# A change to a kernel

A Trainium2 kernel in raw Bass. Each change is traced through the code before it is run; then its result is given, and at the end why.

## The inputs

From the reference program:

~~~python
kernel_name = 'mk_gnn_ffn_d2_gnn_r16_51b405'
~~~

The reference program's inputs, by name, type and shape:

~~~text
x: float32 [6250, 256]
src: int32 [100000]
dst: int32 [100000]
L0_gnn_W1: float32 [256, 256]
L0_gnn_W2: float32 [256, 256]
L0_gnn_b: float32 [256]
L0_ffn_attention_mask: float32 [8, 1, 1, 256]
L0_ffn_wr: float32 [256, 1]
L0_ffn_br: float32 [1]
L0_ffn_w1: float32 [256, 1024]
L0_ffn_b1: float32 [1024]
L0_ffn_w2: float32 [1024, 256]
L0_ffn_b2: float32 [256]
L1_gnn_W: float32 [256, 256]
L1_gnn_att_src: float32 [8, 32]
L1_gnn_att_dst: float32 [8, 32]
L1_gnn_bias: float32 [256]
L1_gnn_W_res: float32 [256, 256]
L1_gnn_ln1_g: float32 [256]
L1_gnn_ln1_b: float32 [256]
L1_gnn_ln2_g: float32 [256]
L1_gnn_ln2_b: float32 [256]
L1_gnn_ffn_w1: float32 [256, 1024]
L1_gnn_ffn_b1: float32 [1024]
L1_gnn_ffn_w2: float32 [1024, 256]
L1_gnn_ffn_b2: float32 [256]
L1_ffn_Wr: float32 [256, 8]
L1_ffn_br: float32 [8]
L1_ffn_W1: float32 [8, 256, 256]
L1_ffn_b1: float32 [8, 256]
L1_ffn_g1: float32 [8, 256]
L1_ffn_be1: float32 [8, 256]
L1_ffn_m1: float32 [8, 256]
L1_ffn_v1: float32 [8, 256]
L1_ffn_W2: float32 [8, 256, 256]
L1_ffn_b2: float32 [8, 256]
L1_ffn_g2: float32 [8, 256]
L1_ffn_be2: float32 [8, 256]
L1_ffn_m2: float32 [8, 256]
L1_ffn_v2: float32 [8, 256]
L1_ffn_Wo: float32 [8, 256, 256]
L1_ffn_bo: float32 [8, 256]
~~~

## The kernel

This version passes the check below. Parts that the changes do not touch are left out, as marked.

~~~python
from collections import namedtuple
from contextlib import ExitStack
import numpy as np
import concourse.bass as bass
from concourse import mybir
F32 = mybir.dt.float32
F32R = mybir.dt.float32r
BF16 = mybir.dt.bfloat16
I32 = mybir.dt.int32
U32 = mybir.dt.uint32
ALU = mybir.AluOpType
ACT = mybir.ActivationFunctionType
AX = mybir.AxisListType
P = 128
# ... lines 15 to 26 left out
Q = 32
# ... lines 28 to 37 left out
RU = 7
RP = 6
RW = 5
RV = 4
RN = 4
KB = 16
GROUPS = [list(range(4 * g, min(4 * g + 4, NT))) for g in range(13)]
SGROUPS = GROUPS[:11] + [[44, 45], [46, 47, 48]]
HALVES = [tiles[i:i + 2] for tiles in SGROUPS for i in (0, 2) if tiles[i:i + 2]]
NSUM = 22
LGROUPS = [[0, 1], [2, 3, 4]] + [list(range(4 * g + 1, 4 * g + 5)) for g in range(1, 12)]
LHALVES = [tiles[i:i + 2] for tiles in LGROUPS for i in (0, 2) if tiles[i:i + 2]]
LGROUP_OF = [g for g, tiles in enumerate(LGROUPS) for _ in tiles]
# ... lines 51 to 57 stand in the diff
RA = 10
RO = 2
RG = 4
RH = 4
RL = 4
EARLY, BESIDE, POOLED = 3, 5, 11
UE = 9
NE = 4 * UE
NFW = 10
# ... lines 67 to 80 left out
    def wait_ge(self, sem, value):
        if self.seen.get(id(sem), 0) < value:
            self.seen[id(sem)] = value
            self.eng.wait_ge(sem, value)
# ... lines 85 to 99 left out
        ins = pe.matmul(ps, lhs(p), rhs(q), start=(first and i == 0), stop=(last and i == 2), skip_group_check=True)
# ... lines 101 to 236 left out
def prep_act(nc, c, b, S, A):
# ... lines 238 to 253 left out
        ins = a.activation(c.ACC[:, k, :], c.X[:, k, :], ACT.Square, bias=b.NM[:, k:k + 1], accum_out=b.SSQ[:, k:k + 1])
# ... lines 255 to 258 left out
    for j in range(UE):
        a.wait_ge(S.ol_t, j + 1)
        a.copy(b.OLT[:, 512 * j:512 * j + 512], c.PB[(1, 5, 6, 7)[j % 4]][:, :]).then_inc(S.ol_out, 1)
    a.wait_ge(S.w_t, 1)
    a.copy(b.Wt[:, 0, :], c.PB[2][:, 0:D])
    a.copy(b.Wt[:, 1, :], c.PB[3][:, 0:D]).then_inc(S.w_t_out, 1)
    a.wait_ge(S.wa_mm, 1)
    a.copy(b.WAf[:, :, :].rearrange("p k n -> p (k n)"), c.PB[4][:, 0:32]).then_inc(S.wa, 1)
# ... lines 267 to 296 left out
        to, of = (x[:, :].rearrange("w (i r) -> w i r", i=3)[:, :, P * i:P * i + P] for x in (b.DRB, b.DRF))
# ... lines 298 to 304 left out
    pe, PB = nc.tensor, c.PB
# ... lines 306 to 344 left out
def prep_dve(nc, c, b, S):
    v, PB = nc.vector, c.PB
    on = Awaited(v)
# ... lines 348 to 359 left out
    own.done(v.tensor_scalar(b.RW[:, :], b.it32[:, P:P + 1], Q - 1, None, ALU.bitwise_and))
# ... lines 361 to 445 left out
    own.done(v.tensor_scalar(b.D2[:, :, :], b.D2[:, :, :], float(Q) - 0.5, None, ALU.is_lt))
    v.tensor_scalar(b.DQ[:, :], b.DQ[:, :], float(Q - 1) + 0.5, None, ALU.is_gt)
# ... lines 448 to 459 left out
    S = named(nc, c, "prep", "dve iota eps src_in dst_in ol hist deg degroot summed mean squares std scale table table_a tab0_out "
                           "w_in ident w_t w_t_out atb wa_mm wa wa_lo wa_out rows_in row_num row_rel row_out zeros zero_out early_in ol_t ol_out parts look ab hi ahead scaled flag")
# ... lines 462 to 468 left out
def general_targets(nc, c, b, G, A):
    dst = b.WIN[:, :, :].rearrange("p a b -> p (a b)")[:, 0:NG]
# ... lines 471 to 486 left out
def general_first_dve_tile(v, c, b, G, t):
    v.tensor_scalar(b.OR[:, 0, :, :].rearrange("p a n -> p (a n)"), c.iotaf[:, :], b.RL[:, 0:1], None,
                    ALU.is_equal).then_inc(G.onehot, 1)
# ... lines 490 to 493 left out
    v.tensor_scalar(b.RL[:, 0:1], b.RL[:, 0:1], float(-P), None, ALU.add)
def general_first_pe_tile(pe, c, b, G):
    pe.wait_ge(G.onehot, 1)
    pe.matmul(c.PB[0][:, 0:257], b.OR[:, 0, :, :].rearrange("p a n -> p (a n)"), b.G[:, 0, 0, :], start=True,
              stop=True).then_inc(G.sum, 1)
def general_first(nc, c, b, G, A):
# ... lines 500 to 505 left out
    with nc.Fori(0, NG) as g:
        general_source_pool(nc.gpsimd, c, b, G, g, b.G[:, 0, 0, 0:256], c.tab0)
        v.tensor_copy(b.RL[:, 0:1], dst[:, bass.ds(g, 1)])
        nc.all_engine_barrier()
        with nc.Fori(0, NT) as t:
# ... lines 511 to 513 left out
            nc.gpsimd.sem_clear(G.onehot)
# ... lines 515 to 518 left out
def pick_views(b):
    flat, at = b.G[:, :, :, :].rearrange("p a b c -> p (a b c)"), 0
    q = Bag()
    def part(n):
        nonlocal at
        at += n
        return flat[:, at - n:at]
# ... lines 526 to 538 left out
    PB = c.PB
# ... lines 540 to 557 left out
    v.tensor_scalar(q.CJ, q.WK, q.NONE, None, ALU.is_ge, ALU.add, accum_out=q.CN).then_inc(S.part, 1)
# ... lines 559 to 592 left out
    PB = c.PB
# ... lines 594 to 602 left out
def first_plan(fast, pieces):
# ... lines 604 to 611 left out
    def units():
        waiting = []
        for u in range(NS):
            if u % 2 == 0:
                plan.append(("edges", u // 2))
            n, at = divmod(u - SPLIT0, SPLITS)
            if 0 <= n < NPIECE and at in SPLIT_STEPS:
                plan.append((SPLIT_STEPS[at], n))
# ... lines 620 to 622 left out
            if u % 6 == 5 or u == NS - 1:
                plan.append(("evac", u // 6))
# ... lines 625 to 637 left out
    def dense(g, h):
# ... lines 639 to 642 left out
        plan.append(("turn_rows", h))
        wsum(h)
        yield 0
        for z in range(8 * nh + 2):
            flush()
            hh, m = divmod(z, 8)
            if z < 8 * nh:
                plan.append(("hidden", h + hh, m))
# ... lines 651 to 655 left out
            if hh < nh - 1 and m == 6:
                plan.append(("turn_rows", h + hh + 1))
# ... lines 658 to 701 left out
def first_work(tok, _):
    step, *x = tok
    out = []
    def add(engine, what, us, needs, gives=None, lag=0.0, **more):
        out.append(Work(engine, what, us, lag, tuple(n for n in needs if n), what if gives is None else gives, **more))
    if step == "edges":
# ... lines 708 to 712 left out
        if fetched:
            add("SP", tok, 0.45, [u > UE + 1 and ("onehot", u + 1)], gives=("fetch", u), lag=3.0)
        add("DVE", tok, 1.65 if split else 0.28, [split and ("fetch", u - 1), split and ("edges", UE - 1),
                                                   u + 2 >= RH and ("edges", u + 2 - RH)],
            gives=("onehot", u + 2))
        add("PE", tok, 0.85, [*(("gather", p) for p in late), u >= 2 and ("onehot", u),
                              u % 3 == 0 and u >= 6 and ("evac", u // 3 - 2)], lag=LATE)
    elif step == "evac":
# ... lines 721 to 724 left out
        add("DVE", tok, 0.3 * len(TW[t]), [t and ("tile", t - 1)])
    elif step == "tile":
        t, = x
        add("PE", tok, 0.25 * len(TW[t]), [("shift", t), ("evac", TW[t][-1]), t and ("sums", t - 1)], lag=LATE)
        add("ACT", ("sums", t), 0.55, [tok])
    elif step == "inputs":
        k, = x
        add("DVE", tok, 1.95, [("sums", k), k >= 2 and ("turn_uv", k - 2)])
    elif step == "turn_uv":
        k, = x
        add("PE", tok, 0.43, [("inputs", k)], lag=LATE, bank=2, frees=("uv_lo", k), known=(("product", k - 1),) if k else ())
# ... lines 736 to 739 left out
    elif step == "product":
        k, = x
        add("PE", tok, 1.4, [("uv_lo", k), k == 0 and ("onehot", UE + NFW + 2)], lag=LATE, bank=4 + k % 2, frees=("embed", k))
# ... lines 743 to 765 left out
    elif step == "rows":
        h, = x
        g = next(g for g, tiles in enumerate(SGROUPS) if HALVES[h][0] in tiles)
        add("DVE", tok, 0.43 * len(HALVES[h]), [("mom_c", g), h and ("turn_rows", h - 1), h and ("added", h - 1),
                                                h and ("wsum", min(h, NSUM) - 1)])
    elif step == "turn_rows":
        h, = x
        add("PE", tok, 0.22 * len(HALVES[h]), [("rows", h)], lag=LATE, bank=2, frees=("rows_lo", h),
            known=(("hidden", h - 2, 7),) if h >= 2 else ())
        add("ACT", ("rows_hi", h), 0.59, [tok, h >= 2 and ("hidden", h - 2, 7)])
        add("DVE", ("added", h), 0.43 * len(HALVES[h]), [("rows", h), *(("token", k) for k in HALVES[h] if h >= NSUM)])
        add("DVE", ("rows_lo", h), 0.69, [("rows_hi", h), h >= 2 and ("hidden", h - 2, 7)])
# ... lines 778 to 780 left out
    elif step == "hidden":
        h, m = x
        late = half_step(h, m, 2)
        add("PE", tok, 0.36 * len(HALVES[h]), [("rows_lo", h)], lag=LATE, bank=4 + m % 2, frees=("gelu", h, m),
            known=(("ht_lo", *late),) if late else ())
    elif step == "gelu":
        h, m = x
        late, read = half_step(h, m, 2), half_step(h, m, 3)
        add("ACT", tok, 0.48, [("hidden", h, m), late and ("ht_lo", *late)], table="gelu")
# ... lines 790 to 839 left out
        ins = po.tensor_scalar(c.ACC[:, k, :], c.ACC[:, k, :], c.WSEL[:, k:k + 1], None, ALU.mult)
    own.done(ins)
    for k in tiles:
        ins = po.tensor_tensor(c.X[:, k, :], c.X[:, k, :], c.ACC[:, k, :], ALU.add)
# ... lines 844 to 872 left out
        ins = v.tensor_scalar(b.OS[:, i, :], c.iotaf[:, :], c.NODE[:, w:w + 1], float(-P * t), ALU.subtract, ALU.is_equal)
# ... lines 874 to 887 left out
def both_kinds(graph, kinds):
    s = yield
    need, turn = next(graph), 0
    while need is not None or kinds:
# ... lines 892 to 894 left out
        if need is not None and need <= s and (turn == 0 or not kinds):
            need = next(graph, None)
            turn = 1
            s = yield True
        elif kinds:
            turn = 0
# ... lines 901 to 913 left out
    b.G = c.GE
# ... lines 915 to 917 left out
    b.WIN = sb("WIN", [P, RW, 257])
# ... lines 919 to 928 left out
    b.RL = sb("RL", [P, 2])
# ... lines 930 to 954 left out
    on = Awaited(sp)
# ... lines 956 to 987 left out
        to, cols = c.WE2[part][:, :, :].bitcast(F32), slice(512 * part, 512 * part + 512)
# ... lines 989 to 1003 left out
    on = Awaited(po)
# ... lines 1005 to 1010 left out
    on = Awaited(po)
# ... lines 1012 to 1020 left out
def pair_ready(on, c, S, s):
    turn, n = divmod(s - 2 * UE, RU)
    if turn == 0 and n < AHEADP:
        on.wait_ge(c.ahead, 32 * AHEADP)
    else:
        on.wait_ge(pair_in(S, s), 32 * (turn + (n >= AHEADP)))
def first_pe(nc, c, b, S, plan, pieces, fast):
    pe, PB = nc.tensor, c.PB
    on = Awaited(pe)
    free = {}
    chosen = pick_views(b)
    for step, *x in plan["PE"]:
        if step == "edges":
# ... lines 1034 to 1038 left out
            on.wait_ge(S.onehot, u + 1)
            if first and w >= 2:
                on.wait_ge(S.evac, w - 1)
            for q in range(4):
                rows = early_rows(c, 4 * u + q) if u < UE else b.G[:, (2 * (u - UE) + q // 2) % RU, q % 2, :]
                ins = pe.matmul(PB[w % 2][Q * q:Q * q + Q, 0:257], b.OR[:, u % RH, q, :], rows,
                                start=first, stop=last)
            ins.then_inc(S.edge_mm, 1)
        elif step == "tile":
            t, = x
            on.wait_ge(S.shift, t + 1)
            on.wait_ge(S.evac, TW[t][-1] + 1)
            if t:
                on.wait_ge(S.sums, t)
            for i, w in enumerate(TW[t]):
                ins = pe.matmul(PB[3][:, 0:257], b.OS[:, i, :], b.WIN[:, w % RW, :], start=(i == 0),
                                stop=(w == TW[t][-1]))
            ins.then_inc(S.tile_mm, 1)
        elif step == "turn_uv":
            k, = x
            on.wait_ge(S.uv, k + 1)
            if 2 in free:
                on.wait_ge(*free[2])
# ... lines 1062 to 1065 left out
            free[2] = (S.uv_lo, k + 1)
        elif step == "product":
# ... lines 1068 to 1071 left out
            if bank in free:
                on.wait_ge(*free[bank])
# ... lines 1074 to 1078 left out
            free[bank] = (S.et, k + 1)
        elif step == "turn_rows":
# ... lines 1081 to 1083 left out
            if 2 in free:
                on.wait_ge(*free[2])
# ... lines 1086 to 1090 left out
            free[2] = (S.rows_lo, h + 1)
        elif step == "hidden":
# ... lines 1093 to 1095 left out
            if bank in free:
                on.wait_ge(*free[bank])
# ... lines 1098 to 1102 left out
            free[bank] = (S.gelu, q + 1)
# ... lines 1104 to 1113 left out
        elif step == "pick":
            n, = x
            if n == 0 and fast:
                on.wait_ge(S.evac, NW)
                on.wait_ge(S.sums, NT)
            pick_pe(pe, on, c, chosen, S, n)
def first_dve(nc, c, b, S, plan, pieces, fast):
    v, PB = nc.vector, c.PB
    on = Awaited(v)
    own = Own(v, S.dve)
    ACC, X = c.ACC, c.X
    chosen, sums = pick_views(b), 0
    def onehot(u):
# ... lines 1127 to 1130 left out
        one_hots(v, c, b.OR[:, u % RH, :, :], u).then_inc(S.onehot, 1)
# ... lines 1132 to 1136 left out
    if fast:
        v.memset(b.G[:, :, :, 256:257], 1.0)
        onehot(0)
        onehot(1)
# ... lines 1141 to 1144 left out
    for step, *x in plan["DVE"]:
# ... lines 1146 to 1149 left out
        elif step == "edges":
# ... lines 1151 to 1154 left out
            onehot(u + 2)
# ... lines 1156 to 1160 left out
        elif step == "inputs":
            k, = x
            f = b.UV[:, k % 2, 1, :]
            if fast:
                on.wait_ge(S.sums, k + 1)
# ... lines 1166 to 1237 left out
        elif step == "wsum":
            h, = x
            sums = h + 1
# ... lines 1241 to 1249 left out
        elif step == "token":
# ... lines 1251 to 1255 left out
            on.wait_ge(S.wsum, sums)
# ... lines 1257 to 1298 left out
def first_act(nc, c, b, S, plan):
    a, PB = nc.scalar, c.PB
    on = Awaited(a)
    on.wait_ge(S.consts, 80)
    for step, *x in plan["ACT"]:
        if step == "piece_hi":
# ... lines 1305 to 1308 left out
            a.copy(b.FWs[:, 1, :].bitcast(F32R), b.FWs[:, 0, :]).then_inc(S.piece_hi, 1)
        elif step == "evac":
# ... lines 1311 to 1314 left out
            a.copy(b.WIN[:, w % RW, :], PB[w % 2][:, 0:257]).then_inc(S.evac, 1)
        elif step == "sums":
            t, = x
            on.wait_ge(S.tile_mm, t + 1)
            a.copy(b.CNT[:, t:t + 1], PB[3][:, 256:257])
            a.copy(c.ACC[:, t, :], PB[3][:, 0:256]).then_inc(S.sums, 1)
        elif step == "uv_hi":
# ... lines 1322 to 1325 left out
            a.copy(b.UVr[0][:, :], PB[2][:, :]).then_inc(S.uv_hi, 1)
# ... lines 1327 to 1344 left out
        elif step == "rows_hi":
# ... lines 1346 to 1350 left out
            a.copy(halved(b.YT[0][:, r, :], n), halved(PB[2][:, :], n)).then_inc(S.rows_hi, 1)
# ... lines 1352 to 1359 left out
        elif step == "ht_hi":
# ... lines 1361 to 1365 left out
            a.copy(b.HT[0][:, q % 3, 0:n], b.TF[:, q % 2, 0:n]).then_inc(S.ht_hi, 1)
def first_layer(nc, c, A):
# ... lines 1368 to 1371 left out
    S = named(nc, c, "l1", "dve consts w_in0 w_in1 w_lo pair_in0 pair_in1 pair_in2 pair_in3 pair_in4 pair_in5 pair_in6 edge_mm onehot evac shift tile_mm sums uv uv_t uv_hi uv_lo "
                           "uv_mm et emb ssq length var std rows rows_t rows_hi rows_lo wsum hid gelu ht_hi ht_lo "
                           "out_mm taken part total piece_in piece_hi piece_lo piece_out selected pool xvar xstd we_in")
    G = named(nc, c, "l1g", "row onehot sum")
# ... lines 1376 to 1422 left out
def attend_plan():
    plan = [("rows", 0), ("turn_rows", 0)]
    for g, tiles in enumerate(GROUPS):
# ... lines 1426 to 1431 left out
        for i, k in enumerate(tiles):
            plan.append(("products", g, i, k))
            if i == 0 and g + 1 < len(GROUPS):
                plan.append(("turn_rows", g + 1))
# ... lines 1436 to 1483 left out
    on = Awaited(po)
# ... lines 1485 to 1496 left out
def attend_pe(nc, c, b, S, plan):
    pe, PB = nc.tensor, c.PB
    on = Awaited(pe)
    for step, *x in plan:
        if step == "turn_rows":
# ... lines 1502 to 1526 left out
def attend_act(nc, c, b, S, A, plan):
    a, PB = nc.scalar, c.PB
    on = Awaited(a)
# ... lines 1530 to 1532 left out
    for step, *x in plan:
# ... lines 1534 to 1537 left out
        elif step == "turn_rows":
            g, = x
            r, n = g % 2, P * len(GROUPS[g])
            for k in range(2):
# ... lines 1542 to 1549 left out
                a.copy(b.ZT[0][:, r, k, 0:n], b.TZ[:, k, 0:n]).then_inc(S.z_hi, 1)
        elif step == "products":
            g, i, k = x
            on.wait_ge(S.prod, k + 1)
            a.copy(c.ACC[:, k, :], PB[2 + k % 3][:, 0:256]).then_inc(S.h_out, 1)
            a.copy(b.AD[:, k, :], PB[2 + k % 3][:, 256:272]).then_inc(S.a_out, 1)
# ... lines 1556 to 1561 left out
    a.copy(b.NDS[:, :, 0:16], b.ND[:, :, :]).then_inc(S.nd_exp, 1)
# ... lines 1563 to 1567 left out
def attend_dve(nc, c, b, S, plan):
    v, PB = nc.vector, c.PB
    on = Awaited(v)
    own = Own(v, S.dve)
    ACC, X = c.ACC, c.X
    for step, *x in plan:
# ... lines 1574 to 1602 left out
        elif step == "turn_rows":
# ... lines 1604 to 1647 left out
    S = named(nc, c, "att", "dve pool bias_in updated gw_in var std rows z_t z_out z_hi z_lo prod "
                            "bias xd_out h_out a_out res res_out0 res_out1 res_out2 res_out3 tab1_out top top_mm em ns nd nd_exp nd_lo nd_out head_in")
# ... lines 1650 to 1652 left out
    attend_pe(nc, c, b, S, plan)
    attend_act(nc, c, b, S, A, plan)
    attend_dve(nc, c, b, S, plan)
    nc.gpsimd.wait_ge(S.tab1_out, 16 * 14)
    c.nd_out = S.nd_out
    nc.all_engine_barrier()
    st.close()
def nd_in(S, r):
# ... lines 1661 to 1666 stand in the diff
    return 16 * sum(quarters_of(i) for i in range(w + 1))
def sum_in(S, t):
    return (S.sum_in0, S.sum_in1)[t % 2]
def last_unit(w):
    return min(3 * w + 2, NJ - 1)
def slot_in(S, t):
    return (S.self_in0, S.self_in1, S.self_in2, S.self_in3)[t % 4]
def x_slot(t):
    return (t + 3) % RX
# ... lines 1676 to 1679 left out
def edge_stream(fast):
# ... lines 1681 to 1696 left out
    for tok in (("row", 0), ("window", 0), ("row", 1), ("window", 1), ("fetch_self", 0),
                ("fetch_self", 1), ("residual", 0), ("residual", 1)):
        put(tok, 0.0)
    for j in range(2):
        put(("onehot", j), 0.0)
    put(("rowhot", 0), 0.0)
    put(("row", RO), 0.0)
    put(("rowhot", 1), 0.0)
# ... lines 1705 to 1707 left out
    for i in range(NJ + 1):
        if i == 2:
            put(("constants",), 0.0)
        if i < NJ:
            if i % 3 == 0 and i // 3 + 2 < NW:
                put(("window", i // 3 + 2), 0.0)
            put(("weight", i), 0.4)
            put(("weigh", i), 1.2)
            if i + 2 < NJ:
                put(("onehot", i + 2), 0.2)
                put(("rowhot", i + 2), 0.5)
# ... lines 1719 to 1728 left out
        if i:
            put(("sum", i - 1), 1.8)
            if i % 3 == 0 or i == NJ:
                w = (i - 1) // 3
                put(("evac", w), 0.3)
# ... lines 1734 to 1745 left out
def node_stream(g):
# ... lines 1747 to 1758 left out
    yield ("turn_rows", h), 1.8, (("rows_lo", h),)
    yield ("pause", g), 1.4, ()
    for z in range(8 * nh + 1):
        hh, m = divmod(z, 8)
        if z < 8 * nh:
            yield ("hidden", h + hh, m), 0.8, (("ht_lo", h + hh, m),)
# ... lines 1765 to 1770 left out
        if hh == 0 and nh == 2 and m == 5:
            yield ("turn_rows", h + 1), 0.5, (("rows_lo", h + 1),)
# ... lines 1773 to 1784 left out
def expert_stream():
    parts = [[] for _ in LGROUPS]
    for it in range(NI + 1):
        p = parts[min(it // 8, len(LGROUPS) - 1)]
        old, new = it >= 1, it < NI
        def layer(i, l, m):
            p.append((("layer", i, l, m), 1.5, (("h_lo", i, l, m),)))
# ... lines 1792 to 1794 left out
        if new:
            layer(it, 0, 0)
            layer(it, 0, 1)
# ... lines 1798 to 1802 left out
        if new:
            layer(it, 1, 0)
            layer(it, 1, 1)
    return parts
def last_plan(fast):
# ... lines 1808 to 1822 left out
    for s in range(len(LGROUPS) + 2):
# ... lines 1824 to 1830 left out
        done, at = [0.0, 0.0, 0.0], [0, 0, 0]
        while any(at[i] < len(lists[i]) for i in range(3)):
            i = min((i for i in range(3) if at[i] < len(lists[i])), key=lambda i: FRONT[i] * done[i] / whole[i])
            item = lists[i][at[i]]
            put[i](item)
            done[i] += item[1]
            at[i] += 1
# ... lines 1838 to 1843 left out
def needed_by(step, x, late):
    if step == "layer":
# ... lines 1846 to 1850 left out
    if step == "hidden":
# ... lines 1852 to 1854 left out
    if step in ("turn_rows", "rows"):
# ... lines 1856 to 1860 left out
    return step in ("mom2_a", "fetch_x") and late[0] in ("taken", "ht_lo")
def with_weights(plan):
    uses = []
    for n, (step, *x) in enumerate(plan):
        if step == "layer" and x[2] == 0:
# ... lines 1866 to 1868 left out
    at, early = {}, plan.index(("affine",))
    for q, (n, piece, key) in enumerate(uses):
        at.setdefault(uses[q - RQ + 1][0] if q >= RQ - 1 else early, []).append(("weights", q, piece, key))
    out = []
    for n, x in enumerate(plan):
        out.extend(at.get(n, ()))
        out.append(x)
    return out
def rounds_of(program):
    bank, turn = {}, 0
    for step in program["PE"]:
        if step[0] in ROTATING:
            bank[step] = ROUND[turn % len(ROUND)]
            turn += 1
# ... lines 1883 to 1885 left out
def added_counts():
    n, at = 0, {}
    for it in range(NI):
        for h in range(2):
            for i in range(len(LGROUPS[it // 8][2 * h:2 * h + 2])):
                n += 1
                at[it, h, i] = n
    return at
ADDED = added_counts()
def last_added(it):
    tiles = LGROUPS[it // 8]
    return ADDED[it, (len(tiles) - 1) // 2, (len(tiles) - 1) % 2]
Work = namedtuple("Work", "engine step us lag needs gives bank frees table known", defaults=(None, None, None, ()))
ROTATING = ("turn_rows", "hidden", "layer", "xturn", "router", "share_turn", "bo")
AHEAD = {"PE": 20, "ACT": 40, "DVE": 40, "SP": 24, "POOL": 1}
HOP, DRAIN, SWAP, SPARE = 0.06, 0.15, 1.28, 0.1
FRONT = (0.9, 1.0, 1.0)
SHIFT = {
    ("ACT", "evac"): -70, ("ACT", "gelu"): -60, ("ACT", "ht_hi"): 30, ("ACT", "rows_hi"): 30, ("ACT", "xrows_hi"): 50,
    ("ACT", ("relu", 0)): 50, ("ACT", ("relu", 1)): 50, ("DVE", "add"): 50, ("DVE", "ht_lo"): -30, ("DVE", "keep"): 10,
    ("DVE", "mom2_b"): -4, ("DVE", "mom2_c"): -50, ("DVE", "mom_a"): -20, ("DVE", "node"): 2, ("DVE", "out_add"): 20,
    ("DVE", "rows"): -60, ("DVE", "self"): 40, ("DVE", "shares"): -40, ("DVE", "weigh"): 19, ("DVE", ("h_lo", 0)): -10,
    ("DVE", ("h_lo", 1)): -5,
}
DUE = {None: 0.0}
GATHER, LANDING, LATE = 5.08, 2.1, 2.5
FIRST_AHEAD = {"PE": 14, "ACT": 14, "DVE": 14, "SP": 8, "POOL": 1}
# ... lines 1913 to 1916 left out
def work_of(tok, slot_of):
    step, *x = tok
    out = []
    def add(engine, what, us, needs, gives=None, lag=0.0, **more):
        out.append(Work(engine, what, us, lag, tuple(n for n in needs if n), what if gives is None else gives, **more))
    if step == "weight":
        j, = x
        add("POOL", ("gather", j), GATHER, [j >= RP and ("sums", (j - RP) // 3)], lag=LANDING)
        add("DVE", tok, 0.44, [("gather", j), ("factors", j)])
    elif step == "weigh":
        add("DVE", tok, 1.14, [("weight", x[0])])
    elif step == "onehot":
        j, = x
        add("DVE", tok, 0.2, [j >= RL and ("sums", (j - RL) // 3)])
    elif step == "rowhot":
        j, = x
        add("DVE", tok, 0.28, [("row", j), j >= 2 and ("factors", j - 2)])
    elif step == "row":
        j, = x
        add("SP", tok, 0.45, [j >= RO and ("rowhot", j - RO)], lag=3.5)
    elif step == "window":
        w, = x
# ... lines 1939 to 1945 stand in the diff
        if j == last_unit(w):
            add("PE", ("sums", w), 0.3 + 0.44 * (j - 3 * w + 1), [
                *((name, i) for name in ("onehot", "weigh") for i in range(3 * w, j + 1)), w and ("evac", w - 1)], lag=DRAIN)
    elif step == "evac":
        w, = x
        add("ACT", tok, 0.35, [("sums", w), w >= RV and ("place", w - RV)])
    elif step == "place":
        w, = x
        add("SP", tok, 2.3, [("evac", w), w and ("place", w - 1)], lag=2.4)
    elif step == "fetch_sums":
        t, = x
        add("SP", tok, 0.9, [("place", TW[t][-1]), t >= 2 and ("add", t - 2)], lag=4.5)
    elif step == "add":
        t, = x
        add("DVE", tok, 0.95, [("fetch_sums", t), ("self", t)])
# ... lines 1961 to 1975 left out
    elif step == "weights":
        q, piece, key = x
        old = slot_of.get(q - RQ)
        read = [] if old is None else [("layer", old[0], old[1], 1)] if old[1] < 2 else [
# ... lines 1980 to 1994 left out
    elif step in ("mom_a", "mom2_a"):
# ... lines 1996 to 1998 left out
    elif step in ("mom_b", "mom2_b"):
# ... lines 2000 to 2003 left out
    elif step in ("mom_c", "mom2_c"):
        add("DVE", tok, 0.17, [("root" if step == "mom_c" else "root2", x[0])])
    elif step == "rows":
        h, = x
        g = LGROUP_OF[LHALVES[h][0]]
        add("DVE", tok, 0.36 * len(LHALVES[h]), [("mom_c", g), h and ("turn_rows", h - 1), h and ("keep", h - 1), g and ("xturn", g - 1, 1)])
# ... lines 2010 to 2012 left out
    elif step == "turn_rows":
        h, = x
        add("PE", tok, 0.214 * len(LHALVES[h]), [("rows", h)], lag=DRAIN, bank="turn", frees=("rows_out", h))
# ... lines 2016 to 2019 left out
    elif step == "hidden":
# ... lines 2021 to 2024 left out
        add("PE", tok, 0.351 * len(LHALVES[h]), [("rows_lo", h)], lag=DRAIN, bank="turn", frees=("gelu", h, m),
# ... lines 2026 to 2030 left out
    elif step == "output":
        h, m = x
        n = len(LHALVES[h])
        add("PE", tok, 0.351 * n, [("ht_lo", h, m), h and m == 0 and ("taken", h - 1)], lag=DRAIN)
# ... lines 2035 to 2037 left out
    elif step == "prepare":
        g, s = x
        n = len(LGROUPS[g])
        if s == 0:
            add("DVE", ("xrows", g), 0.34 * n, [("mom2_c", g), ("turn_rows", LHALF_OF[LGROUPS[g][-1]]), ("keep", LHALF_OF[LGROUPS[g][-1]]), g and ("xturn", g - 1, 1)])
        elif s == 1:
            for k in range(2):
                add("PE", ("xturn", g, k), 0.106 * n, [("xrows", g)], lag=DRAIN, bank="turn", frees=("xrows_lo", g),
                    known=(("layer", 8 * g - 9, 0, 1),) if g >= 2 else ())
                add("ACT", ("xrows_hi", g, k), 0.14 * n, [("xturn", g, k), g >= 2 and ("layer", 8 * g - 9, 0, 1)])
        elif s == 2:
            add("PE", ("router", g), 0.48 * n, [("xrows_lo", g), ("affine",)], lag=DRAIN, bank="turn", frees=("logit", g),
                known=(("share", g - 1),) if g else ())
        elif s == 4:
            add("PE", ("share_turn", g), 0.1 * n, [("share", g)], lag=DRAIN, bank="turn", frees=("share_out", g),
                known=(("bo", g - 1, 4 + halves_in(g - 1)),) if g else ())
            add("ACT", ("share_out", g), 0.15 * n, [("share_turn", g), g and ("bo", g - 1, 4 + halves_in(g - 1))])
        elif s in (5, 6) and LGROUPS[g][2 * (s - 5):2 * (s - 5) + 2]:
            add("PE", ("bo", g, s), 0.22 * len(LGROUPS[g][2 * (s - 5):2 * (s - 5) + 2]), [("share_out", g)], lag=DRAIN, bank="turn",
                frees=("bo_add", g, s))
# ... lines 2058 to 2060 left out
    elif step == "logit":
        g, = x
        add("DVE", tok, 0.75, [("router", g), g and ("share", g - 1)])
        add("ACT", ("exp", g), 0.17, [tok], table="exp")
    elif step == "share":
        g, = x
        add("DVE", tok, 1.1, [("exp", g), g and ("share_turn", g - 1), *(added_all(8 * g - 9) if g >= 2 else ())])
    elif step == "bo_add":
        g, s = x
        n = len(LGROUPS[g][2 * (s - 5):2 * (s - 5) + 2])
        if n:
            add("DVE", tok, 0.36 * n, [("bo", g, s), ("xrows", g)])
    elif step == "layer":
# ... lines 2074 to 2076 left out
        add("PE", tok, 0.352 * n if n > 1 else 0.66, [("weights", it, l), *needs], lag=DRAIN, bank="turn", frees=("relu", it, l, m),
# ... lines 2078 to 2080 left out
        read = [] if not it else [("layer", it - 1, 1, 1)] if l == 0 else [("products", it - 1, h) for h in range(halves_in((it - 1) // 8))]
# ... lines 2082 to 2085 left out
    elif step == "products":
        it, h = x
        n = len(LGROUPS[it // 8][2 * h:2 * h + 2])
        add("PE", tok, 0.702 * n, [("weights", it, 2), ("h_lo", it, 1, 0), ("h_lo", it, 1, 1)], lag=DRAIN, bank=OUTS[h],
            frees=("out_add", it, h))
# ... lines 2091 to 2095 left out
def kind_of(step):
    return step[0] if step[0] not in ("layer", "relu", "h_hi", "h_lo") else (step[0], step[2])
# ... lines 2098 to 2100 left out
    for tok in plan:
# ... lines 2102 to 2110 left out
def latest_starts(log):
    end, due, start, pe = last_end(log), {}, {}, None
    for t, work, needs in reversed(log):
        done = due.get(work.gives, end + work.lag) - work.lag
        if work.engine == "PE":
# ... lines 2116 to 2121 left out
def one_pass(queue, ahead, latest):
    queue = {e: list(works) for e, works in queue.items()}
    clock, at, freed, log = {e: 0.0 for e in ahead}, {}, {}, []
    turn, table = 0, "gelu"
    def all_needs(work):
        bank = ROUND[turn % len(ROUND)] if work.bank == "turn" else work.bank
        return work.needs + ((freed[bank],) if bank in freed else ())
    def begin(work):
        needs = all_needs(work)
        if any(n not in at for n in needs + work.known):
            return None
        return max([clock[work.engine]] + [at[n] + HOP + SPARE for n in needs])
    while any(queue.values()):
# ... lines 2135 to 2152 left out
        if work.bank is not None:
            bank = ROUND[turn % len(ROUND)] if work.bank == "turn" else work.bank
            turn += work.bank == "turn"
            freed[bank] = work.frees
# ... lines 2157 to 2159 left out
        at[work.gives] = clock[e] + work.lag
# ... lines 2161 to 2164 left out
    for tok in plan:
# ... lines 2166 to 2168 left out
def last_alloc(nc, sb):
# ... lines 2170 to 2173 left out
    b.G = sb("G8", [P, RP, 4, 272])
    b.OR2 = sb("OR2", [P, RL, 4, Q])
    b.OT = sb("OT", [3 * Q, 2, 512], BF16)
    b.ROW = sb("ROW", [3 * Q, RO, 512], BF16)
    b.NDW = sb("NDW", [3 * Q, RN, 4, 16], BF16)
    b.WIN = sb("WIN2", [P, RV, 264])
    b.SUMS = [sb("SUMa", [P, 2, 264]), sb("SUMb", [P, 2, 264])]
    b.E1 = sb("E1", [P, 4, 16])
# ... lines 2182 to 2210 left out
def general_second_alloc(nc, sb):
    b = Bag()
    b.ACC = sb("ACCg", [P, NT, D])
    b.G = sb("Gg", [P, 2, 272])
    b.WG = sb("WGg", [P, 264])
    b.OR = sb("ORg", [P, P])
    b.WIN = sb("WINg", [P, 4, 264])
    b.E1 = sb("E1g", [P, 16])
    b.IX = sb("IXg", [P, 2], I32)
    b.RL = sb("RLg", [P, 2])
    return b
def general_second_weights(v, c, b, G):
    row, fac = b.G[:, 0, :], b.G[:, 1, 0:24].bitcast(BF16)
    own = Own(v, G.step)
    own.done(v.tensor_tensor(b.E1[:, :], fac[:, 0:16], fac[:, 16:32], ALU.add))
    own.done(v.tensor_tensor(b.E1[:, :], b.E1[:, :], fac[:, 32:48], ALU.add))
    own.done(v.tensor_tensor(b.E1[:, :], b.E1[:, :], row[:, 256:272], ALU.mult))
    own.done(v.tensor_tensor(b.WG[:, 256:264], b.E1[:, 0:8], b.E1[:, 8:16], ALU.max))
    v.tensor_tensor(b.WG[:, 0:256].rearrange("p (h d) -> p h d", h=8), row[:, 0:256].rearrange("p (h d) -> p h d", h=8),
                    b.WG[:, 256:264].unsqueeze(2).to_broadcast([P, 8, 32]), ALU.mult)
def general_second_dve_tile(v, c, b, G, t):
    v.tensor_scalar(b.OR[:, :], c.iotaf[:, :], b.RL[:, 0:1], None, ALU.is_equal).then_inc(G.onehot, 1)
# ... lines 2233 to 2237 left out
    v.tensor_scalar(b.RL[:, 0:1], b.RL[:, 0:1], float(-P), None, ALU.add)
def general_second_pe_tile(pe, c, b, G):
    pe.wait_ge(G.onehot, 1)
    pe.matmul(c.PB[0][:, 0:264], b.OR[:, :], b.WG[:, :], start=True, stop=True).then_inc(G.sum, 1)
def general_second_factors_pool(po, c, b, G):
    po.wait_ge(G.onehot, 1)
# ... lines 2244 to 2248 left out
    po.sem_clear(G.onehot)
def general_second(nc, c, G, A):
# ... lines 2251 to 2260 left out
    with nc.Fori(0, NG) as g:
        general_source_pool(nc.gpsimd, c, b, G, g, b.G[:, 0, :], c.tab1)
        own = Own(v, G.step)
        own.done(v.tensor_copy(b.RL[:, 0:1], dst[:, bass.ds(g, 1)]))
        own.done(v.tensor_scalar(b.RL[:, 1:2], b.RL[:, 0:1], float(NP - 1), None, ALU.min))
        v.tensor_copy(b.IX[:, 1:2], b.RL[:, 1:2]).then_inc(G.onehot, 1)
# ... lines 2267 to 2274 left out
        with nc.Fori(0, NT) as t:
# ... lines 2276 to 2278 left out
            nc.gpsimd.sem_clear(G.onehot)
# ... lines 2280 to 2285 left out
def last_sp(nc, c, b, S, A, plan, fast, out):
    sp = nc.sync
    on = Awaited(sp)
# ... lines 2289 to 2293 left out
    for step, *x in plan["SP"]:
        if step == "constants":
            last_consts_sp(sp, b, S, A)
        elif step == "window":
# ... lines 2298 to 2302 left out
            if w >= RN:
                on.wait_ge(S.nd_mm, last_unit(w - RN) + 1)
            for u in range(4):
                sp.dma_start(b.NDW[:, w % RN, u, :], c.ndt[bass.ds(first[4 * (w % 2) + u], Q), :].rearrange(
                    "n (a c) -> (n a) c", a=3)).then_inc(nd_in(S, w % RN), 16)
        elif step == "row":
            j, = x
            if j >= RO:
                on.wait_ge(S.rowhot, j - RO + 1)
            sp.dma_start(b.ROW[:, j % RO, :], c.relrow[j // 3, 512 * (j % 3):512 * (j % 3) + 512].partition_broadcast(3 * Q)).then_inc(
                row_in(S, j), 16)
        elif step == "place":
# ... lines 2315 to 2319 left out
            on.wait_ge(S.evac, w + 1)
            if w:
                on.wait_ge(S.placed, placed_upto(w - 1))
            for u in range(quarters_of(w)):
                sp.dma_start(c.part[u % 2][bass.ds(heads[4 * (w % 2) + u], Q), :], b.WIN[Q * u:Q * u + Q, w % RV, :]).then_inc(
                    S.placed, 16)
        elif step == "fetch_sums":
            t, = x
            on.wait_ge(S.placed, placed_upto(TW[t][-1]))
            if t >= 2:
                on.wait_ge(S.sums, t - 1)
# ... lines 2331 to 2337 left out
        elif step == "fetch_x":
# ... lines 2339 to 2343 left out
            at = x_slot(t)
            sp.dma_start(b.XR[:, at:at + n, :], xdv[:, t:t + n, :]).then_inc(S.x_in0 if g % 2 == 0 else S.x_in1, 16)
# ... lines 2346 to 2355 left out
        elif step == "store":
# ... lines 2357 to 2359 left out
            at, full = x_slot(t), n - (t + n == NT)
            sp.dma_start(out[P * t:P * (t + full), :].rearrange("(t p) d -> p t d", p=P),
                         b.XR[:, at:at + full, :]).then_inc(stored(S, g), 16)
            if full < n:
                sp.dma_start(out[P * (NT - 1):N, :], b.XR[0:N - P * (NT - 1), at + full, :]).then_inc(S.stored_end, 16)
# ... lines 2365 to 2378 left out
def last_pool(nc, c, b, S):
    po = nc.gpsimd
    on = Awaited(po)
    for j in range(NJ):
        if j >= RP:
            on.wait_ge(S.edge_mm, j - RP + 1)
        for u in range(4):
            po.indirect_dma_start(b.G[:, j % RP, u, :], None, c.tab1, bass.IndirectOffsetOnAxis(
                ap=c.SRCL[:, 4 * j + u:4 * j + u + 1].bitcast(U32), axis=0)).then_inc(g_in(S, j % RP), 16)
def last_pe(nc, c, b, S, plan):
    pe, PB = nc.tensor, c.PB
    on = Awaited(pe)
    free, bank_of, slot_of = {}, rounds_of(plan), piece_slots(plan)
    def bank(i):
        if i in free:
            on.wait_ge(*free[i])
    def weights(it, l):
        q = slot_of[it, l]
        on.wait_ge(piece_in(S, q), 16 * (q // RQ + 1))
        return q % RQ
    for step, *x in plan["PE"]:
        if step == "sums":
            w, = x
            for j in range(3 * w, last_unit(w) + 1):
                on.wait_ge(S.onehot, j + 1)
                on.wait_ge(S.product, j + 1)
                if j == 3 * w and w:
                    on.wait_ge(S.evac, w)
                for u in range(4):
                    ins = pe.matmul(PB[2][Q * u:Q * u + Q, 0:264], b.OR2[:, j % RL, u, :], b.G[:, j % RP, u, 0:264],
                                    start=(j == 3 * w), stop=(j == last_unit(w)))
                ins.then_inc(S.edge_mm, 1)
# ... lines 2411 to 2422 stand in the diff
            h, = x
            half, to = LHALVES[h], bank_of[step, h]
            on.wait_ge(S.rows, h + 1)
            bank(to)
            for kk in range(2):
                for i in range(len(half)):
                    ins = pe.transpose(PB[to][:, 256 * kk + P * i:256 * kk + P * i + P], b.YM[:, i, P * kk:P * kk + P],
                                       c.ident[:, :])
            ins.then_inc(S.rows_t, 1)
            free[to] = (S.rows_out, h + 1)
        elif step == "hidden":
            h, m = x
            n, q, to = P * len(LHALVES[h]), 8 * h + m, bank_of[step, h, m]
# ... lines 2436 to 2442 left out
            free[to] = (S.gelu, q + 1)
# ... lines 2444 to 2453 left out
        elif step == "xturn":
            g, k = x
            to = bank_of[step, g, k]
# ... lines 2457 to 2461 left out
            free[to] = (S.xrows_lo, 2 * g + k + 1)
        elif step == "router":
            g, = x
            L, r, to = len(LGROUPS[g]), g % 2, bank_of[step, g]
            on.wait_ge(S.router, 1)
# ... lines 2467 to 2476 left out
            free[to] = (S.logit, g + 1)
        elif step == "share_turn":
            g, = x
            to = bank_of[step, g]
# ... lines 2481 to 2485 left out
            free[to] = (S.share_out, g + 1)
        elif step == "bo":
            g, s = x
            to = bank_of[step, g, s]
            on.wait_ge(S.router, 1)
# ... lines 2491 to 2496 left out
            free[to] = (S.bo_add, k + 1)
        elif step == "layer":
            it, l, m = x
            g, e = divmod(it, 8)
            r, n, to = g % 2, P * len(LGROUPS[g]), bank_of[step, it, l, m]
# ... lines 2502 to 2513 left out
            free[to] = (S.h2_relu if l else S.h1_relu, 2 * it + m + 1)
        elif step == "products":
# ... lines 2516 to 2527 left out
            free[to] = (S.out_add, ADDED[it, h, len(tiles) - 1])
def last_act(nc, c, b, S, plan):
    a, PB = nc.scalar, c.PB
    on = Awaited(a)
    bank_of = rounds_of(plan)
    for step, *x in plan["ACT"]:
        if step == "deviation":
            on.wait_ge(S.bn_var, 2)
            for l in range(2):
                var = b.CV[:, 5 * l + 4, :]
                a.activation(var, var, ACT.Sqrt).then_inc(S.bn_std, 1)
        elif step == "evac":
            w, = x
            on.wait_ge(S.edge_mm, min(3 * w + 3, NJ))
            if w >= RV:
                on.wait_ge(S.placed, placed_upto(w - RV))
            a.copy(b.WIN[:, w % RV, :], PB[2][:, 0:264]).then_inc(S.evac, 1)
        elif step == "root":
            g, = x
            sl = slice(LGROUPS[g][0], LGROUPS[g][-1] + 1)
            on.wait_ge(S.var, g + 1)
            a.activation(c.TMPC[:, sl], c.TMPA[:, sl], ACT.Sqrt).then_inc(S.std, 1)
        elif step == "root2":
            g, = x
            sl = slice(LGROUPS[g][0], LGROUPS[g][-1] + 1)
            on.wait_ge(S.xvar, g + 1)
            a.activation(c.TMPC[:, sl], c.TMPA[:, sl], ACT.Sqrt).then_inc(S.xstd, 1)
        elif step == "rows_out":
            h, = x
            n, of = P * len(LHALVES[h]), bank_of["turn_rows", h]
# ... lines 2558 to 2566 left out
        elif step == "rows_hi":
# ... lines 2568 to 2572 left out
            a.copy(halved(b.YT[0][:, r, :], n), halved(b.TY[:, :], n)).then_inc(S.rows_hi, 1)
        elif step == "gelu":
            h, m = x
            n, q, of = P * len(LHALVES[h]), 8 * h + m, bank_of["hidden", h, m]
# ... lines 2577 to 2582 left out
        elif step == "ht_hi":
# ... lines 2584 to 2588 left out
            a.copy(b.HT[0][:, q % 3, 0:n], b.TF[:, q % 2, 0:n]).then_inc(S.ht_hi, 1)
        elif step == "xrows_hi":
# ... lines 2591 to 2595 left out
            a.copy(b.YMT[0][:, r, k, 0:n], PB[bank_of["xturn", g, k]][:, 0:n]).then_inc(S.xrows_hi, 1)
        elif step == "share_out":
# ... lines 2598 to 2602 left out
            a.copy(b.WTr[:, 0:n], PB[bank_of["share_turn", g]][0:24, 0:n]).then_inc(S.share_out, 1)
        elif step == "exp":
            g, = x
            L = len(LGROUPS[g])
            on.wait_ge(S.centred, g + 1)
            a.activation(b.LG[:, 0:L, :], b.LG[:, 0:L, :], ACT.Exp).then_inc(S.expd, 1)
        elif step == "relu":
            it, l, m = x
            g, e = divmod(it, 8)
            n, of, q = P * len(LGROUPS[g]), bank_of["layer", it, l, m], 2 * e + m
# ... lines 2613 to 2620 left out
        elif step == "h_hi":
# ... lines 2622 to 2626 left out
            a.copy(b.H[l][0][:, m, 0:n], b.TM[:, m, 0:n]).then_inc(S.h2_hi if l else S.h1_hi, 1)
# ... lines 2628 to 2637 left out
def last_dve_consts(v, on, own, c, b, S):
# ... lines 2639 to 2645 left out
        ins = v.tensor_tensor(b.BIA[:, l, :], b_, be_, ALU.add)
# ... lines 2647 to 2656 left out
    v.tensor_tensor(b.WRr[:, :, 1, :], wr, b.WRr[:, :, 0, :].bitcast(F32), ALU.subtract).then_inc(S.router, 1)
def last_dve(nc, c, b, S, plan, fast):
    v, PB = nc.vector, c.PB
    on = Awaited(v)
    own = Own(v, S.dve)
    AR, XR = b.AR, b.XR
    bank_of = rounds_of(plan)
    def rowhot(j):
# ... lines 2665 to 2667 left out
        v.tensor_scalar(b.OT[:, j % 2, :], b.ROW[:, j % RO, :], c.pmod[0:3 * Q, 0:1], None,
                        ALU.is_equal).then_inc(S.rowhot, 1)
    weights_done = 0
    for step, *x in plan["DVE"]:
        if step == "variance":
            last_dve_variance(v, on, b, S)
        elif step == "affine":
            last_dve_consts(v, on, own, c, b, S)
        elif step == "rowhot":
            rowhot(*x)
        elif step == "weight":
            j, = x
# ... lines 2680 to 2687 stand in the diff
        elif step == "weigh":
            j, = x
            on.wait_ge(own.sem, weights_done)
            row = b.G[:, j % RP, :, 0:256].rearrange("p u (h d) -> p u h d", h=8)
            v.tensor_tensor(row, row, b.G[:, j % RP, :, 256:264].unsqueeze(3).to_broadcast([P, 4, 8, 32]),
                            ALU.mult).then_inc(S.product, 1)
        elif step == "onehot":
            j, = x
            if j >= RL:
                on.wait_ge(S.edge_mm, j - RL + 1)
            one_hots(v, c, b.OR2[:, j % RL, :, :], j).then_inc(S.onehot, 1)
# ... lines 2699 to 2703 left out
        elif step == "add":
# ... lines 2705 to 2710 left out
            v.tensor_tensor(c.DEN[:, t, :], c.DEN[:, t, :], one[:, 256:264], ALU.add).then_inc(S.sums, 1)
        elif step == "shares":
            g, = x
            t = LGROUPS[g]
            if fast:
                on.wait_ge(S.sums, t[-1] + 1)
# ... lines 2717 to 2734 left out
        elif step in ("mom_a", "mom2_a"):
            g, = x
            moments_a(v, on, c, own, stats_done, own.sem, slice(LGROUPS[g][0], LGROUPS[g][-1] + 1), c.MEAN)
        elif step in ("mom_b", "mom2_b"):
            g, = x
            moments_b(v, on, c, own, slice(LGROUPS[g][0], LGROUPS[g][-1] + 1)).then_inc(S.var if step == "mom_b" else S.xvar, 1)
        elif step in ("mom_c", "mom2_c"):
# ... lines 2742 to 2803 left out
        elif step == "xrows_lo":
            g, = x
            r, n = g % 2, P * len(LGROUPS[g])
            for k in range(2):
# ... lines 2808 to 2810 left out
                v.tensor_tensor(b.YMT[1][:, r, k, 0:n], PB[bank_of["xturn", g, k]][:, 0:n],
                                b.YMT[0][:, r, k, 0:n].bitcast(F32), ALU.subtract).then_inc(S.xrows_lo, 1)
        elif step == "logit":
            g, = x
            L = len(LGROUPS[g])
            lg = b.LG[:, 0:L, :]
            on.wait_ge(S.logit_mm, g + 1)
            sums = PB[bank_of["router", g]][:, 0:16 * L].rearrange("p (i e) -> p i e", e=16)
            own.done(v.tensor_tensor(lg, sums[:, :, 0:8], b.brr[:, :].unsqueeze(1).to_broadcast([P, L, 8]), ALU.add))
            v.tensor_tensor(lg, sums[:, :, 8:16], lg, ALU.add).then_inc(S.logit, 1)
# ... lines 2821 to 2843 left out
        elif step == "bo_add":
# ... lines 2845 to 2847 left out
            for i, k in pair:
                on.wait_ge(S.bo_mm, pair[-1][1] + 1)
                o = D * (i % 2)
                v.tensor_tensor(XR[:, x_slot(k), :], PB[bank_of["bo", g, s]][:, o:o + D], XR[:, x_slot(k), :],
# ... lines 2852 to 2884 left out
def last_layers(nc, c, A, out):
    S = named(nc, c, "last", "dve consts g_in0 g_in1 g_in2 g_in3 g_in4 g_in5 nd_in0 nd_in1 nd_in2 nd_in3 row_in0 row_in1 rowhot onehot "
                             "nd_mm factor product edge_mm evac placed sum_in0 sum_in1 sums self_in0 self_in1 self_in2 self_in3 "
                             "weighed_self x_in0 x_in1 res_in0 res_in1 res_add var std rows scaled kept rows_t rows_out rows_hi rows_lo "
                             "hid gelu ht_hi ht_lo out_ffn taken xvar xstd bn_var bn_std affine router xrows xrows_t "
# ... lines 2890 to 2892 left out
    G = named(nc, c, "lastg", "row onehot sum step own out")
# ... lines 2894 to 2920 left out
def program(nc, A, out):
# ... lines 2922 to 2948 left out
    c.PB = [ctx.enter_context(nc.psum_tensor(f"PB{i}", [P, 512], F32)) for i in range(8)]
# ... lines 2950 to 2964 left out
    at = nc.sbuf_top
    c.EROW = nc.alloc_sbuf_tensor_at("EROW", [P, 257 * NE], F32, offset=at)
    c.EREST = nc.alloc_sbuf_tensor_at("EREST", [P, 4 * NW + 513], F32, offset=at + -(-1028 * NE // 32) * 32)
    c.FW = [nc.alloc_sbuf_tensor_at("FWh", [P, 5120], F32R, offset=at), nc.alloc_sbuf_tensor_at("FWl", [P, 5120], F32R, offset=at + 20480)]
# ... lines 2969 to 2999 left out
def layout(inputs):
# ... lines 3001 to 3011 left out
    f["quarter_rows"] = np.repeat(quarters.T, Q, axis=0)
# ... lines 3013 to 3027 left out
~~~

## The check

Each version is built for the chip and then run in the instruction-level simulator with its race detector on. The run must end, and the outputs must be finite and agree with the reference within bounds. A version can fail by a data race, a semaphore race, a deadlock, NaN or inf, wrong values, a read of memory that it has not written, or a refusal by the build. The simulator fills memory that was never written with NaN and refuses most reads of bytes that still belong to an earlier tile.

## Change 1, to the kernel above

~~~diff
--- before.py
+++ after.py
@@ -51,7 +51,7 @@
 LHALF_OF = [h for h, tiles in enumerate(LHALVES) for _ in tiles]
 LHALF = [LHALF_OF[tiles[0]] for tiles in LGROUPS]
 NI = 8 * len(LGROUPS)
-ROUND = (3, 4, 6)
+ROUND = (3, 4, 6, 1)
 OUTS = (7, 0)
 RQ = 6
 RX = 12
@@ -1661,6 +1661,8 @@
     return (S.nd_in0, S.nd_in1, S.nd_in2, S.nd_in3)[r]
 def row_in(S, j):
     return (S.row_in0, S.row_in1)[j % RO]
+def factors_at(i):
+    return 264 + 64 * (i % 2)
 def quarters_of(w):
     return 4 if w < NW - 1 else 2
 def placed_upto(w):
@@ -1939,7 +1941,7 @@
         add("SP", tok, 2.6, [w >= RN and ("factors", last_unit(w - RN))], lag=6.0)
     elif step == "factors":
         i, = x
-        add("PE", tok, 0.14, [("rowhot", i), ("window", i // 3)], lag=DRAIN, bank=1, frees=("weight", i))
+        add("PE", tok, 0.14, [("rowhot", i), ("window", i // 3), i >= 2 and ("weight", i - 2)], lag=DRAIN)
     elif step == "sum":
         j, = x
         w = j // 3
@@ -2411,12 +2413,12 @@
         elif step == "factors":
             i, = x
             on.wait_ge(S.rowhot, i + 1)
-            if i:
-                on.wait_ge(S.factor, i)
-            w = i // 3
+            if i >= 2:
+                on.wait_ge(S.factor, i - 1)
+            w, at = i // 3, factors_at(i)
             on.wait_ge(nd_in(S, w % RN), 64 * (w // RN + 1))
             for u in range(4):
-                ins = pe.matmul(PB[1][:, 16 * u:16 * u + 16], b.OT[:, i % 2, P * u:P * u + P], b.NDW[:, w % RN, u, :],
+                ins = pe.matmul(PB[2][:, at + 16 * u:at + 16 * u + 16], b.OT[:, i % 2, P * u:P * u + P], b.NDW[:, w % RN, u, :],
                                 start=True, stop=True)
             ins.then_inc(S.nd_mm, 1)
         elif step == "turn_rows":
@@ -2680,8 +2682,9 @@
             on.wait_ge(g_in(S, j % RP), 64 * (j // RP + 1))
             on.wait_ge(S.nd_mm, j + 1)
             on.wait_ge(own.sem, weights_done)
-            v.tensor_tensor(b.E1[:, :, :], b.G[:, j % RP, :, 256:272], PB[1][:, 0:64].rearrange("p (u c) -> p u c", u=4),
-                            ALU.mult).then_inc(S.factor, 1)
+            at = factors_at(j)
+            v.tensor_tensor(b.E1[:, :, :], b.G[:, j % RP, :, 256:272],
+                            PB[2][:, at:at + 64].rearrange("p (u c) -> p u c", u=4), ALU.mult).then_inc(S.factor, 1)
             on.wait_ge(S.factor, j + 1)
             own.mark(v.tensor_tensor(b.G[:, j % RP, :, 256:264], b.E1[:, :, 0:8], b.E1[:, :, 8:16], ALU.max))
             weights_done = own.n
~~~

### Trace

**Step 1. The diff, hunk by hunk.**
- `ROUND = (3, 4, 6, 1)`: PSUM bank 1 joins the rotation used by turn_rows, hidden, layer, xturn, router, share_turn and bo.
- `factors_at(i)`: new helper, column 264 for even i and 328 for odd i.
- Scheduler model of "factors": loses `bank=1, frees=("weight", i)` and gains a need on `("weight", i - 2)`.
- `last_pe`, "factors": the wait goes from `S.factor >= i` to `S.factor >= i - 1`. The output moves from `PB[1][:, 0:64]` to `PB[2][:, at:at + 64]`.
- `last_dve`, "weight": the PSUM operand moves to `PB[2][:, at:at + 64]`.

**Step 2. Bank 1 in the rotation.** Does another printed user of PB[1] remain in the last phase? The factors were its printed user. OUTS names banks 7 and 0, the window sums use 2, and the rotation uses 3, 4, 6 and now 1. The bank of the "output" step is not printed. Both `rounds_of` and `one_pass` index `ROUND[turn % len(ROUND)]`, and the PE steps keep `free[to]` per bank. For example, a "hidden" in bank 1 records `(S.gelu, q + 1)`. The next user of bank 1 calls `bank(to)` where that line is printed, as in turn_rows. The first user has no earlier reader to wait for. Nothing printed breaks here.

**Step 3. Shapes and bytes.** The columns used in PB[2] are 0:264 for sums, 264:328 for even factors and 328:392 for odd factors. The bank holds 512 fp32 columns, and 392 fits. Each matmul writes 16 columns on 128 partitions, from `OT[:, i % 2, P * u:P * u + P]`. The DVE instruction has one SBUF input and one PSUM input, so it is legal. The names agree: PE writes at `factors_at(i)`, DVE reads at `factors_at(j)`, and no read precedes its write, because DVE waits for `S.nd_mm >= j + 1`.

**Step 4. Reuse of a column slot.**
- i = 0: no factor wait, writes 264:328.
- i = 1: no factor wait, writes 328:392.
- i = 2: waits for `S.factor >= 1`, so weight 0 has read 264:328.
- i = 3: waits for `S.factor >= 2`, so weight 1 has read 328:392.
- i = 30: waits for 29, so weight 28 is done with its slot.
- The last unit NJ-1 waits for NJ-2, which covers weight NJ-3.

By address, the double buffer is right. The count is on one semaphore incremented once per unit by DVE, so no other increment can meet it.

**Step 5. Can a factors matmul damage a window sum?** Factors use `start=True`, which the Trainium skill (PSUM) says clears the written bits of the whole 2 KiB bank over every written quadrant. With 128 output partitions that is all four quadrants of bank 2, columns 0:264 included. A factors step between two matmuls of an open sums group would make the next one overwrite its partial sum.

The "sums" step decides this. `for j in range(3 * w, last_unit(w) + 1)` issues all units in one step; for w = 0 that is j = 0, 1, 2, with 12 matmuls in succession. The factors step is a separate PE step, so it falls before or after the group. After the group only bits are cleared, and the data stays for `a.copy(b.WIN..., PB[2][:, 0:264])`. In the other direction, sums with `start=(j == 3 * w)` leaves the factor data alone too, and each factors matmul starts afresh. The arithmetic survives.

**Step 6. Does a wait inside sums create a cycle?** Sums w waits for products up to unit 3w+2, which need `S.nd_mm >= 3w + 3`. The model has weight needing factors, and sums needing weigh. Thus factors 3w+2 precede sums w on PE. The new factors wait is weaker than the old one, so no cycle comes from it.

**Step 7. Factors against the DVE read in one bank.** Previously factors i waited for `S.factor >= i`, so the previous DVE read of bank 1 had ended. Take i = 1 now. PE has `on.wait_ge(S.rowhot, 2)`, no factor wait, and the nd window wait, then writes `PB[2][:, 328:392]`.

DVE's weight 0 waits for the gather and for `S.nd_mm >= 1`, then reads `PB[2][:, 264:328]`. Does rowhot 1 come after weight 0? `put(("rowhot", 1), 0.0)` stands in the prologue, before `put(("weight", 0), 0.4)`, and rowhot 1 needs only its row for j < 2. So it does not carry weight 0's completion. Sums 0 would carry product 0, but it needs weigh 1, hence factors 1, so it comes later on PE. In the opposite direction weight 0 waits only for one `nd_mm`, not two. Neither access is ordered after the other.

A middle unit is alike: for i = 10, factors wait for `S.factor >= 9` (weight 8) while weight 9 may be reading the other half of bank 2. In the stream, rowhot 10 is put after weigh 8, before weight 9.

**Step 8. Do disjoint columns excuse this?** The same skill page says any pairing of two engines on one bank and one 32-partition quadrant collides, disjoint columns included, and readers mostly get wrong data. Both accesses span partitions 0 to 127 of bank 2, so every quadrant is shared.

**Step 9. Factors against the ACT evacuation.** After sums w, ACT waits on `S.edge_mm` and reads `PB[2][:, 0:264]`. The only printed PE wait on that read is `on.wait_ge(S.evac, w)`, inside the next sums step. Factors 3w+3 or 3w+4 carry no evac wait and may write columns 264 and up during the copy. Before the change bank 2 held only the sums, and that evac wait guarded it completely.

**Step 10. Sums against the DVE weight.** While PE runs sums 0, DVE may read the factors of unit 3 from bank 2. Weight 3 waits for `nd_mm >= 4` and its gather, with nothing on `S.edge_mm` or `S.evac`. That is a third unordered pair in one bank. The printed evac, sums and weight lines do not close it; intervening steps in the unseen plan could order some instances.

**Step 11. Weighing.** Addresses, accumulation bits and semaphore counts hold. What fails is bank exclusivity: bank 2 is now touched by PE, DVE and ACT with waits that protect only column ranges. The earliest pair is factors 1 on PE beside weight 0 on DVE, unordered by any printed line; the evac and sums pairs follow. The forecast is a PSUM bank conflict reported as a data race. The remaining doubt is whether the detector judges by bank or only by bytes.

Verdict before the run: it fails with a data race (chance of passing: 14 in 100).

### Result

The version failed with a data race.

~~~text
PsumBankConflict: PSUM bank conflict (core 0): PE WRITE(PB2) and the earlier DVE READ(PB2) both use PSUM bank 2, partitions 0-31, and nothing orders them: the earlier instruction is DVE instruction #2019 and engine PE is only synchronized with DVE instructions through #2018.
Prior Instruction I-49000 : DVE TensorTensor wait:S[last_nd_mm]>=1 out=[dt.float32@E1_set:[[64, 128], [1, 64]]] in=[dt.float32@G8_set+256:[[6528, 128], [272, 4], [1, 16]], dt.float32@PB2_set+264:[[512, 128], [1, 64]]] op=AluOpType.mult  update:S[last_factor]++1
Current Instruction I-32982 :  PE Matmult wait:S[last_rowhot]>=2 out=[dt.float32@PB2_set+328:[[512, 128], [1, 16]]] in=[dt.bfloat16@NDW_set:[[256, 96], [1, 16]], dt.bfloat16@OT_set+512:[[1024, 96], [1, 128]]] start_tensor_calc=True stop_tensor_calc=True tile_size=(128, 128) tile_position=(0, 0) 
~~~

## Trying a fix

Step 7 found this pair: the Matmult waiting `last_rowhot` >= 2 and writing PB2 from column 328 is factors 1; DVE #2019, reading column 264, is weight 0. Steps 9 and 10 name two more pairs; one `free[2]` chain through PE covers all three.

~~~diff
--- before.py
+++ after.py
@@ -1942,5 +1942,6 @@
     elif step == "factors":
         i, = x
-        add("PE", tok, 0.14, [("rowhot", i), ("window", i // 3), i >= 2 and ("weight", i - 2)], lag=DRAIN)
+        add("PE", tok, 0.14, [("rowhot", i), ("window", i // 3), i >= RP and ("sums", (i - RP) // 3)], lag=DRAIN, bank=2,
+            frees=("weight", i))
     elif step == "sum":
         j, = x
@@ -1948,5 +1949,6 @@
         if j == last_unit(w):
             add("PE", ("sums", w), 0.3 + 0.44 * (j - 3 * w + 1), [
-                *((name, i) for name in ("onehot", "weigh") for i in range(3 * w, j + 1)), w and ("evac", w - 1)], lag=DRAIN)
+                *((name, i) for name in ("onehot", "weigh") for i in range(3 * w, j + 1)), w and ("evac", w - 1)], lag=DRAIN,
+                bank=2, frees=("evac", w))
     elif step == "evac":
         w, = x
@@ -2405,6 +2407,7 @@
                 on.wait_ge(S.onehot, j + 1)
                 on.wait_ge(S.product, j + 1)
-                if j == 3 * w and w:
-                    on.wait_ge(S.evac, w)
+                if j == 3 * w:
+                    bank(2)
+                    free[2] = (S.evac, w + 1)
                 for u in range(4):
                     ins = pe.matmul(PB[2][Q * u:Q * u + Q, 0:264], b.OR2[:, j % RL, u, :], b.G[:, j % RP, u, 0:264],
@@ -2414,6 +2417,6 @@
             i, = x
             on.wait_ge(S.rowhot, i + 1)
-            if i >= 2:
-                on.wait_ge(S.factor, i - 1)
+            bank(2)
+            free[2] = (S.factor, i + 1)
             w, at = i // 3, factors_at(i)
             on.wait_ge(nd_in(S, w % RN), 64 * (w // RN + 1))
~~~

Every PE use of bank 2 now waits for the reader of the use before it, so PE, DVE and ACT take the bank in turn, and bank 1 stays in the rotation. The risk is a cycle: sums may wait for a weight whose gather needs those sums. The model carries the same bank order, and the need on `sums` keeps factors behind the group that frees their gather slot. A scheduler dead end in left-out lines remains possible. Chance of passing: 82 in 100.

The patched version passed the check.

The pass confirms that taking bank 2 in turn through `free[2]` satisfies the check, though the patched version was not run on a chip. It cures the fault and keeps bank 1 in `ROUND`. It gives up factors i beside weight i - 1, so the second column slot hides nothing. The chain also orders the ACT copy against the DVE read; no hunk was tested alone, and the scheduler dead end was a guess at left-out lines.

## Why change 1 failed

The deciding rule, stated by the message and the PSUM page of the Trainium skill, goes by bank and quadrant, not by column. Before the change, `on.wait_ge(S.factor, i)` kept the factors and their reader in turn in bank 1, and `on.wait_ge(S.evac, w)` did the same for the sums in bank 2.

A chip would be harmed if the accesses overlapped: the page measured a collision error and mostly wrong reader data for TensorE write against VectorE read, disjoint columns included.

The trace in hindsight. The forecast was right. Step 7 decided it, with step 8 supplying the rule. The result settles step 11's doubt: the checker judges by bank and partitions. The further pairs of steps 9 and 10 were never reported on their own, since the one message names one pair; the patched version orders them too. No step named the ACT copy beside the DVE read, two reads of one bank that the skill page also counts as a collision. Step 10 rested partly on the unseen plan, as step 10 itself said.

To carry over. When different engines use column ranges of one PSUM bank, as in a double buffer made of two such ranges, check order between the engines by bank and 32-partition quadrant, not by columns. Include every other tensor already living in that bank, and pairs of readers on different engines.
